# A change to a kernel

A Trainium2 kernel in Tile for eight cores. Each change is traced through the code before it is run; then its result is given, and at the end why.

## The inputs

From the reference program:

~~~python
kernel_name = 'mk_seq_preln_d1_jaxref_r8_cb44a8'
~~~

The reference program's inputs, by name, type and shape, before any split over the cores:

~~~text
L0_attn_x: bfloat16 [4, 1024, 128]
L0_attn_Wq: bfloat16 [128, 128]
L0_attn_bq: bfloat16 [128]
L0_attn_Wk: bfloat16 [128, 128]
L0_attn_bk: bfloat16 [128]
L0_attn_Wv: bfloat16 [128, 128]
L0_attn_bv: bfloat16 [128]
L0_attn_Wo: bfloat16 [128, 128]
L0_attn_bo: bfloat16 [128]
L0_attn_m: bfloat16 [16]
L0_ffn_router_w: bfloat16 [16, 128]
L0_ffn_gate_up_proj: bfloat16 [16, 128, 256]
L0_ffn_down_proj: bfloat16 [16, 128, 128]
L0_ffn_shared_gate_w: bfloat16 [512, 128]
L0_ffn_shared_up_w: bfloat16 [512, 128]
L0_ffn_shared_down_w: bfloat16 [128, 512]
~~~

## The kernel

This version passes the check below.

~~~python
import math
import ml_dtypes
import numpy as np
import concourse.bass as bass
from concourse import mybir
from concourse.libnrt import PhysicalAddress, logical_to_physical_core_id
from concourse.replica_groups import get_dma_mask_from_physical
F32 = mybir.dt.float32
BF16 = mybir.dt.bfloat16
FP16 = mybir.dt.float16
I16 = mybir.dt.int16
AF = mybir.ActivationFunctionType
ALU = mybir.AluOpType
AX = mybir.AxisListType
POOL = mybir.EngineType.Pool
CAP = 72
NE = 16
SCL = float(2 ** 36)
HLN = 18.0 * math.log(2.0)
def input_shard_spec():
    return {"L0_attn_x": (("core_a", "core_b"), "hbm", None)}
def _consts():
    i = np.arange(128)
    blk = (i[:, None] // 8 == i[None, :] // 8).astype(np.float64)
    upper = 1.0 * (i[:, None] < i[None, :]) - 8192.0 * np.eye(128)
    ones = np.ones((128, 128))
    iota_e = np.tile(512.0 * np.arange(16.0), (128, 4))
    first = np.concatenate([np.eye(128), np.eye(128) - 1.0 / 128.0], axis=1)
    rest = np.concatenate([blk, upper, ones, iota_e], axis=1)
    return first.astype(ml_dtypes.bfloat16), rest.astype(ml_dtypes.bfloat16)
def _slotcodes():
    p = np.arange(128)[:, None]
    c = np.arange(8)[None, :]
    main = 512 * (2 * c + p // 64) + p % 64
    extra = 512 * (p // 8) + 64 + p % 8
    return (np.concatenate([main, extra], axis=1) - 8192).astype(np.float32)
def kernel(tc, ins, outs):
    nc = tc.nc
    ET = mybir.EngineType
    with (
        tc.sbuf_pool(name="w", bufs=1) as wp,
        tc.sbuf_pool(name="s", bufs=1) as sp,
        tc.sbuf_pool(name="rot", bufs=3) as rp,
        tc.psum_pool(name="ps", bufs=6) as pp,
        tc.psum_pool(name="pf", bufs=1) as pf,
        tc.manual_schedule(engines={ET.PE, ET.Activation, ET.DVE, ET.SP, ET.Pool}),
    ):
        _emit(tc, ins, outs, wp, sp, rp, pp, pf)
def _emit(tc, ins, outs, wp, sp, rp, pp, pf):
    nc = tc.nc
    x = ins["L0_attn_x"]
    out = outs[0]
    g = [list(range(8))]
    kw = dict(start=False, stop=True, skip_group_check=True)
    k0 = dict(start=True, stop=False, skip_group_check=True)
    def J(j, w=128):
        return slice(j * w, j * w + w)
    def row(n):
        return ins[n][:].rearrange("(o f) -> o f", o=1)
    def ps(dt=F32):
        return pp.tile([128, 512 if dt == F32 else 1024], dt, name="ps")
    def v4(t):
        return t[:].rearrange("p (a b) -> p a b", a=4)
    c1, c2 = _consts()
    cstA = wp.tile([128, 256], BF16, name="cstA")
    ident, cen = cstA[:, 0:128], cstA[:, 128:256]
    xt = sp.tile([128, 4, 128], BF16, name="xt")
    cst = wp.tile([128, c2.shape[1]], BF16, name="cst")
    wkqv = wp.tile([128, 3, 128], BF16, name="wkqv")
    bkqv = wp.tile([128, 3, 128], BF16, name="bkqv")
    brow = wp.tile([1, 128], BF16, name="brow")
    mrow = wp.tile([1, 16], BF16, name="mrow")
    wo = wp.tile([128, 128], BF16, name="wo")
    rw = wp.tile([16, 128], BF16, name="rw")
    sg = wp.tile([128, 4, 128], BF16, name="sg")
    su = wp.tile([128, 4, 128], BF16, name="su")
    sd = wp.tile([128, 512], BF16, name="sd")
    wgu = [wp.tile([128, 8, 256], BF16, name=f"wgu{h}") for h in range(2)]
    wd = wp.tile([128, NE, 128], BF16, name="wd")
    scode = wp.tile([128, 9], F32, name="scode")
    nc.sync.dma_start(out=xt[:], in_=x[0].rearrange("(p j) f -> p j f", j=4))
    nc.scalar.dma_start(out=cstA[:], in_=nc.inline_tensor(c1, name="ctab")[:])
    nc.sync.dma_start(out=wkqv[:, 0, :], in_=ins["L0_attn_Wk"][:, :])
    nc.sync.dma_start(out=wkqv[:, 1, :], in_=ins["L0_attn_Wq"][:, :])
    nc.scalar.dma_start(out=bkqv[:, 0, :], in_=row("L0_attn_bk").broadcast_to([128, 128]))
    nc.sync.dma_start(out=wkqv[:, 2, :], in_=ins["L0_attn_Wv"][:, :])
    nc.scalar.preload_act_table_set("natural_log_exp_and_others")
    nc.sync.dma_start(out=bkqv[:, 2, :], in_=row("L0_attn_bv").broadcast_to([128, 128]))
    nc.sync.dma_start(out=bkqv[:, 1, :], in_=row("L0_attn_bq").broadcast_to([128, 128]))
    nc.gpsimd.dma_start(out=mrow[:], in_=row("L0_attn_m"))
    nc.gpsimd.dma_start(out=wo[:], in_=ins["L0_attn_Wo"][:, :])
    nc.gpsimd.dma_start(out=rw[:], in_=ins["L0_ffn_router_w"][:, :])
    nc.gpsimd.dma_start(out=brow[:], in_=row("L0_attn_bo"))
    nc.gpsimd.dma_start(out=scode[:], in_=nc.inline_tensor(_slotcodes(), name="stab")[:])
    nc.sync.dma_start(out=cst[:], in_=nc.inline_tensor(c2, name="ctab2")[:])
    nc.sync.dma_start(out=sd[:], in_=ins["L0_ffn_shared_down_w"][:, :])
    nc.sync.dma_start(out=sg[:], in_=ins["L0_ffn_shared_gate_w"][:, :].rearrange("(p c) h -> p c h", c=4))
    nc.sync.dma_start(out=su[:], in_=ins["L0_ffn_shared_up_w"][:, :].rearrange("(p c) h -> p c h", c=4))
    blk, upper, ones = (cst[:, J(i)] for i in range(3))
    irow = cst[0:1, 384:448]
    pid = nc.sync.partition_id()
    dmy = wp.tile([128, 128], BF16, name="dmy")
    nc.vector.memset(dmy[:], 0.0)
    eps = wp.tile([128, 4], F32, name="eps")
    for i, v in enumerate((1e-5, 1e-19, HLN, 0.0)):
        nc.vector.memset(eps[:, i:i + 1], v)
    orow = wp.tile([1, 512], BF16, name="orow")
    nc.vector.memset(orow[:], 1.0)
    recv = sp.tile([128, 2, 8, 256], BF16, name="recv")
    srecv = sp.tile([128, 128], FP16, name="srecv")
    fins = [pf.tile([128, 512], F32, name="fina"), pf.tile([128, 512], F32, name="finb")]
    def fin(j):
        return fins[j % 2][:, J(j // 2)]
    def warm(n, w=4):
        for _ in range(n):
            nc.tensor.matmul(fins[0][:, 0:w * 128].rearrange("p (a b) -> p a b", a=w), lhsT=dmy[:],
                             rhs=dmy[:].unsqueeze(1).broadcast_to([128, w, 128]), start=True, stop=True)
    def hold(b, n, w=3):
        for _ in range(n):
            nc.tensor.matmul(fins[b][:, 0:w * 128].rearrange("p (a b) -> p a b", a=w), lhsT=dmy[:],
                             rhs=dmy[:].unsqueeze(1).broadcast_to([128, w, 128]), **kw)
    warm(6)
    p_xT = ps(BF16)
    for j in range(4):
        nc.tensor.transpose(p_xT[:, J(j)], xt[:, j, :], ident)
    xT = sp.tile([128, 512], BF16, name="xT")
    p_cw = ps()
    cw = wp.tile([128, 384], FP16, name="cw")
    nc.tensor.matmul(p_cw[:, 0:128], lhsT=cen, rhs=wkqv[:, 0, :], **k0)
    p_cw2 = ps()
    nc.tensor.matmul(p_cw2[:, 0:128], lhsT=cen, rhs=wkqv[:, 1, :], **k0)
    st6 = sp.tile([128, 4, 6], F32, name="st6")
    mv = sp.tile([128, 4, 2], F32, name="mv")
    for j in range(4):
        nc.vector.bn_stats(out=st6[:, j, :], in_=xt[:, j, :])
    for j in range(4):
        nc.vector.bn_aggr(out=mv[:, j, :], in_=st6[:, j, :])
    lnv = sp.tile([128, 4], F32, name="lnv")
    std = sp.tile([128, 4], F32, name="std")
    rs1 = sp.tile([128, 4], F32, name="rs1")
    nc.vector.tensor_copy(out=xT[:], in_=p_xT[:, 0:512])
    nc.scalar.activation(lnv[:], mv[:, :, 1], AF.Ln, bias=eps[:, 0:1])
    nc.scalar.copy(cw[:, 0:128], p_cw[:, 0:128])
    nc.scalar.activation(std[:], lnv[:], AF.Exp, scale=0.5, bias=eps[:, 3:4])
    em = sp.tile([1, 16], F32, name="em")
    nc.gpsimd.tensor_scalar(out=em[:], in0=mrow[:], scalar1=-1.0, scalar2=80.0, op0=ALU.mult, op1=ALU.min)
    nc.scalar.activation(em[:], em[:], AF.Exp, bias=eps[0:1, 3:4])
    nc.gpsimd.tensor_scalar(out=em[:], in0=em[:], scalar1=1.0, scalar2=None, op0=ALU.add)
    nc.scalar.activation(rs1[:], lnv[:], AF.Exp, scale=-0.5, bias=eps[:, 3:4])
    dgs = sp.tile([128, 4, 128], FP16, name="dgs")
    for j in range(4):
        nc.vector.tensor_scalar(out=dgs[:, j, :], in0=ident, scalar1=std[:, j:j + 1], scalar2=None, op0=ALU.mult)
    nc.vector.reciprocal(out=em[:], in_=em[:])
    p_v, p_k, p_q = ps(), ps(), ps()
    ss = sp.tile([128, 4, 16], F32, name="ss")
    sq = sp.tile([128, 4, 16, 8], F32, name="sq")
    rk = sp.tile([128, 4, 16], F32, name="rk")
    kn = sp.tile([128, 4, 128], FP16, name="kn")
    vv = sp.tile([128, 4, 128], FP16, name="vv")
    woT = wp.tile([128, 144], BF16, name="woT")
    rhl = wp.tile([128, 2, 16], BF16, name="rhl")
    boc = wp.tile([128, 1], BF16, name="boc")
    wox = wp.tile([128, 144], FP16, name="wox")
    box = wp.tile([1, 144], FP16, name="box")
    def proj_w(p, i):
        for j in range(4):
            nc.tensor.matmul(p[:, J(j)], lhsT=xT[:, J(j)], rhs=cw[:, J(i)], start=(j == 0), stop=False, skip_group_check=True)
    def proj_b(p, i):
        for j in range(4):
            nc.tensor.matmul(p[:, J(j)], lhsT=dgs[:, j, :], rhs=bkqv[:, i, :], **kw)
    warm(1, 2)
    proj_w(p_k, 0)
    nc.tensor.matmul(p_cw2[:, 128:256], lhsT=cen, rhs=wkqv[:, 2, :], **kw)
    nc.scalar.copy(cw[:, 128:384], p_cw2[:, 0:256])
    rs12 = sp.tile([128, 4], F32, name="rs12")
    nc.gpsimd.tensor_scalar(out=rs12[:], in0=rs1[:], scalar1=1e12, scalar2=None, op0=ALU.mult)
    dgr = sp.tile([128, 4, 128], FP16, name="dgr")
    for j in range(4):
        nc.gpsimd.tensor_scalar(out=dgr[:, j, :], in0=ident, scalar1=rs1[:, j:j + 1], scalar2=64.0, op0=ALU.mult, op1=ALU.mult)
    proj_b(p_k, 0)
    for h in range(2):
        nc.scalar.activation(sq[:, J(h, 2)].rearrange("p a b c -> p (a b c)"), p_k[:, J(h, 256)], AF.Square)
    dgf = dgs[:].rearrange("p a b -> p (a b)")
    nc.tensor.matmul(p_q[:], lhsT=cw[:, J(1)], rhs=xT[:], **k0)
    nc.tensor.matmul(p_q[:], lhsT=bkqv[:, 1, :], rhs=dgf, **kw)
    sqq = sp.tile([128, 512], BF16, name="sqq")
    nc.scalar.activation(sqq[:], p_q[:], AF.Square)
    proj_w(p_v, 2)
    proj_b(p_v, 2)
    p_t = ps(BF16)
    nc.tensor.transpose(p_t[:, 0:128], wo[:], ident)
    nc.tensor.transpose(p_t[:, 128:144], rw[:], ident[0:16, 0:16])
    for h in range(2):
        nc.vector.tensor_reduce(out=ss[:, J(h, 2)], in_=sq[:, J(h, 2)], axis=AX.X, op=ALU.add)
    nc.scalar.activation(rk[:], ss[:], AF.Ln, scale=SCL, bias=eps[:, 1:2])
    nc.vector.tensor_copy(out=woT[:], in_=p_t[:, 0:144])
    nc.scalar.activation(rk[:], rk[:], AF.Exp, scale=-0.5, bias=eps[:, 2:3])
    nc.scalar.activation(em[:], em[:], AF.Exp, scale=-math.log(1024.0), bias=eps[0:1, 3:4])
    em8 = sp.tile([1, 16, 8], FP16, name="em8")
    nc.gpsimd.tensor_copy(out=em8[:], in_=em[:].unsqueeze(2).broadcast_to([1, 16, 8]))
    p_ss = fins[1]
    nc.tensor.matmul(p_ss[:], lhsT=blk, rhs=sqq[:], start=True, stop=True)
    p_r, p_t2 = ps(), ps(BF16)
    for i, src in enumerate((sg, su)):
        for c in range(4):
            nc.tensor.transpose(p_t2[:, (4 * i + c) * 128:(4 * i + c + 1) * 128], src[:, c, :], ident)
    nc.tensor.matmul(p_r[:, 0:16], lhsT=cen, rhs=woT[:, 128:144], **k0)
    nc.tensor.matmul(p_r[:, 16:17], lhsT=brow[:], rhs=orow[:, 0:1], **kw)
    nc.tensor.matmul(p_r[:, 20:21], lhsT=em8[:].rearrange("p a b -> p (a b)"), rhs=orow[:, 0:1], **kw)
    for h in range(2):
        nc.vector.tensor_tensor(out=vv[:, J(h, 2)], in0=p_v[:, J(h, 256)].rearrange("p (a b) -> p a b", a=2),
                                in1=rs1[:, J(h, 2)].unsqueeze(2).broadcast_to([128, 2, 128]), op=ALU.mult)
    nc.vector.tensor_tensor(out=rk[:], in0=rk[:], in1=rs12[:].unsqueeze(2).broadcast_to([128, 4, 16]), op=ALU.min)
    rq = sp.tile([128, 512], F32, name="rq")
    nc.scalar.activation(rq[:], p_ss[:], AF.Ln, scale=SCL, bias=eps[:, 1:2])
    nc.scalar.activation(rq[:], rq[:], AF.Exp, scale=-0.5, bias=eps[:, 2:3])
    for h in range(2):
        nc.vector.tensor_tensor(
            out=kn[:, J(h, 2)].rearrange("p a (b c) -> p a b c", c=8),
            in0=p_k[:, J(h, 256)].rearrange("p (a b c) -> p a b c", a=2, c=8),
            in1=rk[:, J(h, 2)].unsqueeze(3).broadcast_to([128, 2, 16, 8]), op=ALU.mult)
    sdv = sd[:].rearrange("p (f c) -> p c f", c=4)
    for c in range(4):
        nc.tensor.transpose(p_t[:, 512 + c * 128:640 + c * 128], sdv[:, c, :], ident)
    sdT = wp.tile([128, 512], BF16, name="sdT")
    nc.scalar.copy(sdT[:], p_t[:, 512:1024])
    p_s = ps()
    warm(1, 3)
    for j in range(4):
        nc.tensor.matmul(p_s[:, 0:128], lhsT=vv[:, j, :], rhs=kn[:, j, :], start=(j == 0), stop=(j == 3), skip_group_check=True)
    p_sb = fins[0]
    nc.tensor.matmul(p_sb[:], lhsT=ones, rhs=dgr[:].rearrange("p a b -> p (a b)"), start=True, stop=True)
    msc = sp.tile([128, 1], F32, name="msc")
    nc.vector.tensor_copy(out=msc[:], in_=p_r[:, 20:21])
    nc.vector.tensor_copy(out=rhl[:, 0], in_=p_r[:, 0:16])
    nc.vector.tensor_copy(out=boc[:], in_=p_r[:, 16:17])
    nc.vector.tensor_tensor(out=rhl[:, 1], in0=p_r[:, 0:16], in1=rhl[:, 0], op=ALU.subtract)
    sT = sp.tile([128, 128], FP16, name="sT")
    nc.vector.scalar_tensor_tensor(out=sT[:], in0=p_s[:, 0:128], scalar=msc[:], in1=blk, op0=ALU.mult, op1=ALU.mult)
    with tc.collective(replica_groups=g, shared_outs=[srecv[:]], sems=1, alternate_barrier_sems=True) as cc:
        for arm in tc.SwitchCoreId([POOL], n=128):
            rank = arm.logical % 8
            src = int(arm) % 128
            dst = logical_to_physical_core_id(arm.logical - rank + (rank ^ 1))
            pa = PhysicalAddress.from_phys(dst, node_id=arm.node_id_4)
            mask = get_dma_mask_from_physical(src_phys=src, dst_phys=dst)
            cc.remote_dma(srecv[:], sT[:], remote_sem=cc.sems[0], pid=pa.pnc, routing_id=pa.rid,
                          dma_engine_mask=mask)
            smask = get_dma_mask_from_physical(src_phys=dst, dst_phys=src)
            cc.wait_inc(cc.sems[0], bin(smask).count("1"), acquire=[srecv[:]])
    iota = wp.tile([128, NE, CAP], I16, name="iota")
    nc.gpsimd.iota(iota[:], pattern=[[512, NE], [1, CAP]], base=-8192, channel_multiplier=0)
    nc.vector.memset(wgu[0][0:1, 0, 0:1], 0.0)
    for h in range(2):
        e0 = slice(8 * h, 8 * h + 8)
        nc.sync.dma_start(out=wgu[h][:], in_=ins["L0_ffn_gate_up_proj"][e0].rearrange("e h f -> h e f"))
    nc.sync.dma_start(out=wd[:], in_=ins["L0_ffn_down_proj"][:].rearrange("e f h -> f e h"))
    nc.vector.scalar_tensor_tensor(out=rq[:], in0=p_sb[:], scalar=1e12 / 64.0, in1=rq[:], op0=ALU.mult, op1=ALU.min)
    qn = sp.tile([128, 512], FP16, name="qn")
    nc.vector.tensor_tensor(out=qn[:], in0=p_q[:], in1=rq[:], op=ALU.mult)
    p_w = ps()
    nc.tensor.matmul(p_w[:, 0:128], lhsT=woT[:, 0:128], rhs=cen, **k0)
    for i in range(2):
        nc.tensor.matmul(p_w[:, 128:144], lhsT=woT[:, 0:128], rhs=rhl[:, i], **kw)
    nc.tensor.matmul(p_w[0:1, 144:272], lhsT=boc[:], rhs=cen, **kw)
    for i in range(2):
        nc.tensor.matmul(p_w[0:1, 272:288], lhsT=boc[:], rhs=rhl[:, i], **kw)
    nc.scalar.copy(wox[:], p_w[:, 0:144])
    nc.scalar.copy(box[:], p_w[0:1, 144:288])
    sgT = wp.tile([128, 512], BF16, name="sgT")
    suT = wp.tile([128, 512], BF16, name="suT")
    p_c, p_l, p_xc, p_cb, p_M = ps(), ps(), ps(), ps(), ps()
    l4 = p_l[:, 0:64].rearrange("p (a b) -> p a b", a=4)
    for j in range(4):
        for i in range(2):
            nc.tensor.matmul(l4[:, j], lhsT=xT[:, J(j)], rhs=rhl[:, i], start=(i + j == 0), stop=False, skip_group_check=True)
        nc.tensor.matmul(p_xc[:, J(j)], lhsT=xT[:, J(j)], rhs=cen, start=(j == 0), stop=False, skip_group_check=True)
    for i, lt in enumerate((sT, srecv)):
        nc.tensor.matmul(p_M[:, 0:144], lhsT=lt[:], rhs=wox[:], start=(i == 0), stop=(i == 1), skip_group_check=True)
        nc.tensor.matmul(p_M[:, 144:272], lhsT=lt[:], rhs=wo[:], **kw)
    mm = sp.tile([128, 272], FP16, name="mm")
    nc.scalar.copy(sgT[:], p_t2[:, 0:512])
    nc.scalar.copy(mm[:, 0:144], p_M[:, 0:144])
    nc.scalar.copy(mm[:, 144:272], p_M[:, 144:272])
    nc.scalar.copy(suT[:], p_t2[:, 512:1024])
    nc.tensor.matmul(l4, lhsT=orow[:, 0:128], rhs=box[:, 128:144].unsqueeze(1).broadcast_to([1, 4, 16]), **kw)
    nc.tensor.matmul(v4(p_xc), lhsT=orow[:, 0:128], rhs=box[:, 0:128].unsqueeze(1).broadcast_to([1, 4, 128]), **kw)
    for j in range(4):
        nc.tensor.matmul(l4[:, j], lhsT=qn[:, J(j)], rhs=mm[:, 128:144], **kw)
    for j in range(4):
        nc.tensor.matmul(p_xc[:, J(j)], lhsT=qn[:, J(j)], rhs=mm[:, 0:128], **kw)
    nc.tensor.matmul(p_c[:, 0:64], lhsT=orow[:, 0:128], rhs=irow, **k0)
    for h in range(2):
        nc.tensor.matmul(fins[h][:, 0:256].rearrange("p (a b) -> p a b", a=2), lhsT=orow[:, 0:128],
                         rhs=brow[:].unsqueeze(1).broadcast_to([1, 2, 128]), **k0)
    def b16(t):
        return t[:].unsqueeze(2).broadcast_to([128, 4, 16])
    mx = sp.tile([128, 4], F32, name="mx")
    nc.vector.tensor_reduce(out=mx[:], in_=l4, axis=AX.X, op=ALU.max)
    ohr = sp.tile([128, 4, 16], BF16, name="ohr")
    nc.vector.tensor_tensor(out=ohr[:], in0=l4, in1=b16(mx), op=ALU.is_ge)
    nc.tensor.matmul(p_c[:, 0:64], lhsT=upper, rhs=ohr[:].rearrange("p a b -> p (a b)"), **kw)
    for j in range(3):
        nb = 3 - j
        nc.tensor.matmul(p_c[:, 16 * (j + 1):64].rearrange("p (a b) -> p a b", a=nb), lhsT=ones,
                         rhs=ohr[:, j:j + 1, :].broadcast_to([128, nb, 16]), **kw)
    hold(1, 5)
    var2 = sp.tile([128, 4], F32, name="var2")
    for j in range(4):
        sq2 = rp.tile([128, 128], BF16, name="sq2")
        nc.scalar.activation(sq2[:], p_xc[:, J(j)], AF.Square, accum_out=var2[:, j:j + 1])
    rs2 = sp.tile([128, 4], F32, name="rs2")
    nc.scalar.activation(rs2[:], var2[:], AF.Ln, scale=1.0 / 128.0, bias=eps[:, 0:1])
    nc.scalar.activation(rs2[:], rs2[:], AF.Exp, scale=-0.5, bias=eps[:, 3:4])
    xc = sp.tile([128, 4, 128], BF16, name="xc")
    code = sp.tile([128, 4], F32, name="code")
    nc.vector.tensor_reduce(out=code[:], in_=p_c[:, 0:64].rearrange("p (a b) -> p a b", a=4), axis=AX.X, op=ALU.min)
    pt = sp.tile([128, 4, NE * CAP], BF16, name="pt")
    iof = iota[:].rearrange("p a b -> p (a b)")
    xcs = sp.tile([128, 4, 128], BF16, name="xcs")
    z = sp.tile([128, 4], F32, name="z")
    codeh = sp.tile([128, 2, 4], FP16, name="codeh")
    def build_p(j):
        nc.vector.tensor_scalar(out=pt[:, j, :], in0=iof, scalar1=code[:, j:j + 1], scalar2=None, op0=ALU.is_equal)
    def build_x(j):
        nc.vector.tensor_scalar(out=xcs[:, j, :], in0=xc[:, j, :], scalar1=z[:, j:j + 1], scalar2=None, op0=ALU.mult)
    build_p(0)
    nc.vector.tensor_copy(out=codeh[:, 0], in_=code[:])
    build_p(1)
    nc.vector.tensor_tensor(out=codeh[:, 1], in0=code[:], in1=codeh[:, 0], op=ALU.subtract)
    nc.vector.scalar_tensor_tensor(out=z[:], in0=mx[:], scalar=-1.0, in1=rs2[:], op0=ALU.mult, op1=ALU.mult)
    nc.scalar.activation(xc[:, 0, :], p_xc[:, J(0)], AF.Copy, scale=rs2[:, 0:1])
    nc.scalar.activation(z[:], z[:], AF.Exp, bias=eps[:, 3:4])
    for j in range(1, 4):
        nc.scalar.activation(xc[:, j, :], p_xc[:, J(j)], AF.Copy, scale=rs2[:, j:j + 1])
    build_p(2)
    nc.vector.tensor_scalar(out=z[:], in0=z[:], scalar1=3e38, scalar2=1.0, op0=ALU.min, op1=ALU.add)
    nc.vector.reciprocal(out=z[:], in_=z[:])
    for j in range(3):
        build_x(j)
    build_p(3)
    build_x(3)
    for j in range(4):
        for i in range(2):
            nc.tensor.matmul(p_cb[:, J(j)], lhsT=codeh[:, i, j:j + 1].broadcast_to([128, 128]), rhs=ident,
                             start=(i + j == 0), stop=(i + j == 4), skip_group_check=True)
    hold(1, 3)
    cb = sp.tile([128, 512], I16, name="cb")
    p_x2 = ps(BF16)
    x2T = sp.tile([128, 512], BF16, name="x2T")
    groups = [(0, 6), (6, 12), (12, 16)]
    shg = {}
    def shared_mm(c):
        pg, pu = ps(), ps()
        nc.tensor.matmul(pg[:], lhsT=sgT[:, J(c)], rhs=x2T[:], start=True, stop=True)
        nc.tensor.matmul(pu[:], lhsT=suT[:, J(c)], rhs=x2T[:], start=True, stop=True)
        shg[c] = (pg, pu)
    def shared_silu(c):
        pg, pu = shg[c]
        sl = rp.tile([128, 512], BF16, name="sl")
        nc.scalar.activation(sl[:], pg[:], AF.Silu)
        shg[c] = (sl, pu)
    def shared_mul(c):
        sl, pu = shg[c]
        av = rp.tile([128, 512], BF16, name="av")
        nc.vector.tensor_tensor(out=av[:], in0=sl[:], in1=pu[:], op=ALU.mult)
        shg[c] = av
    def shared_down(c, js=range(4)):
        for j in js:
            nc.tensor.matmul(fin(j), lhsT=shg[c][:, J(j)], rhs=sdT[:, J(c)], **kw)
    pds = {}
    def dispatch(gi, js):
        a, b = groups[gi]
        n = (b - a) * CAP
        if gi not in pds:
            pds[gi] = ps()
        for j in js:
            nc.tensor.matmul(pds[gi][:, 0:n], lhsT=xcs[:, j, :], rhs=pt[:, j, a * CAP:b * CAP], start=(j == 0), stop=(j == 3))
    xds = {}
    def xdcopy(gi, eng):
        a, b = groups[gi]
        n = (b - a) * CAP
        xd = rp.tile([128, 432], BF16, name="xd")
        if eng == 0:
            nc.scalar.copy(xd[:, 0:n], pds[gi][:, 0:n])
        else:
            nc.vector.tensor_copy(out=xd[:, 0:n], in_=pds[gi][:, 0:n])
        xds[gi] = xd
    rg = {}
    def routed_mm(gi):
        a, b = groups[gi]
        pg, pu = ps(), ps()
        for e in range(a, b):
            s = slice((e - a) * CAP, (e - a + 1) * CAP)
            nc.tensor.matmul(pg[:, s], lhsT=wgu[e // 8][:, e % 8, 0:128], rhs=xds[gi][:, s], start=True, stop=True)
            nc.tensor.matmul(pu[:, s], lhsT=wgu[e // 8][:, e % 8, 128:256], rhs=xds[gi][:, s], start=True, stop=True)
        rg[gi] = (pg, pu)
    ar = sp.tile([128, NE, CAP], BF16, name="ar")
    def routed_silu(gi):
        a, b = groups[gi]
        n = (b - a) * CAP
        pg, pu = rg[gi]
        sl = rp.tile([128, 512], BF16, name="rsl")
        nc.scalar.activation(sl[:, 0:n], pg[:, 0:n], AF.Silu)
        rg[gi] = (sl, pu)
    def routed_mul(gi):
        a, b = groups[gi]
        ne = b - a
        n = ne * CAP
        sl, pu = rg[gi]
        sl3 = sl[:, 0:n].rearrange("p (e s) -> p e s", s=CAP)
        pu3 = pu[:, 0:n].rearrange("p (e s) -> p e s", s=CAP)
        nc.vector.tensor_tensor(out=ar[:, a:b, :], in0=sl3, in1=pu3, op=ALU.mult)
    ys = {}
    def routed_down(gi):
        a, b = groups[gi]
        py = ps()
        for i in range(b - a):
            e = a + i
            nc.tensor.matmul(py[64 * (e % 2):64 * (e % 2) + 64, J(i // 2)], lhsT=ar[:, e, 0:64], rhs=wd[:, e, :],
                             start=True, stop=True)
        ys[gi] = py
    def ycopy(gi):
        a, b = groups[gi]
        yy = rp.tile([128, 384], BF16, name="yy")
        n = (b - a) * 64
        nc.scalar.copy(yy[:, 0:n], ys[gi][:, 0:n])
        ys[gi] = yy
    def extra_down():
        p_y = ps()
        for e in range(NE):
            nc.tensor.matmul(p_y[:, 8 * e:8 * e + 8], lhsT=wd[:, e, :], rhs=ar[:, e, 64:72], start=(e == 0),
                             stop=(e == NE - 1), skip_group_check=True)
        yx = sp.tile([128, 128], BF16, name="yx")
        nc.scalar.copy(yx[:], p_y[:, 0:128])
        return yx
    def extra_turn(yx):
        p_y = ps(BF16)
        nc.tensor.transpose(p_y[:, 0:128], yx[:], ident)
        ye = sp.tile([128, 128], BF16, name="ye")
        nc.scalar.copy(ye[:], p_y[:, 0:128])
        return ye
    pc = sp.tile([128, 9, 512], BF16, name="pc")
    def combine_mat(c):
        eng = nc.gpsimd if c >= 5 else nc.vector
        eng.tensor_scalar(out=pc[:, c, :], in0=cb[:], scalar1=scode[:, c:c + 1], scalar2=None, op0=ALU.is_equal)
    def combine(gi, js=range(4)):
        a, b = groups[gi]
        for i in range((b - a) // 2):
            for j in js:
                nc.tensor.matmul(fin(j), lhsT=pc[:, a // 2 + i, J(j)], rhs=ys[gi][:, J(i)], **kw)
    nc.scalar.preload_act_table_set("silu_and_others")
    for gi in range(3):
        dispatch(gi, [0])
    for j in range(4):
        nc.tensor.transpose(p_x2[:, J(j)], xc[:, j, :], ident)
    nc.scalar.copy(x2T[:], p_x2[:, 0:512])
    nc.scalar.copy(cb[:], p_cb[:])
    for c in range(5, 9):
        combine_mat(c)
    for gi in range(3):
        dispatch(gi, [1])
    shared_mm(0)
    shared_silu(0)
    combine_mat(0)
    for j in range(2, 4):
        for gi in range(3):
            dispatch(gi, [j])
    shared_mul(0)
    xdcopy(0, 0)
    xdcopy(1, 1)
    xdcopy(2, 0)
    shared_down(0)
    routed_mm(0)
    routed_silu(0)
    routed_mm(1)
    routed_silu(1)
    combine_mat(1)
    routed_mul(0)
    routed_mm(2)
    routed_silu(2)
    routed_mul(1)
    routed_mul(2)
    for j in range(4):
        nc.tensor.matmul(fin(j), lhsT=qn[:, J(j)], rhs=mm[:, 144:272], **kw)
        nc.tensor.matmul(fin(j), lhsT=xT[:, J(j)], rhs=ident, **kw)
    shared_mm(1)
    shared_silu(1)
    routed_down(0)
    ycopy(0)
    shared_mm(2)
    shared_silu(2)
    shared_mul(1)
    routed_down(1)
    ycopy(1)
    combine_mat(2)
    shared_mul(2)
    shared_mm(3)
    shared_silu(3)
    routed_down(2)
    yx = extra_down()
    ycopy(2)
    combine_mat(3)
    shared_mul(3)
    combine_mat(4)
    combine(0, [0, 1])
    ye = extra_turn(yx)
    ob = sp.tile([128, 4, 128], BF16, name="ob")
    def finish(j, eng):
        nc.tensor.matmul(fin(j), lhsT=pc[:, 8, J(j)], rhs=ye[:], **kw)
        shared_down(3, [j])
        if eng == 0:
            nc.vector.tensor_copy(out=ob[:, j, :], in_=fin(j))
        else:
            nc.scalar.copy(ob[:, j, :], fin(j))
    def prep(j):
        shared_down(1, [j])
        combine(1, [j])
        shared_down(2, [j])
        combine(2, [j])
    prep(0)
    finish(0, 0)
    prep(1)
    finish(1, 1)
    for j in range(2, 4):
        combine(0, [j])
        prep(j)
        finish(j, j % 2)
    with tc.collective(replica_groups=g, shared_outs=[recv[:]], sems=4, alternate_barrier_sems=True) as cc:
        for arm in tc.SwitchCoreId([POOL], n=128):
            rank = arm.logical % 8
            base = arm.logical - rank
            me = int(arm) % 128
            p0 = logical_to_physical_core_id(base)
            if rank == 0:
                cc.wait_entry_barrier(synchronizes=[recv[:]])
                tot = 0
                for r in range(1, 8):
                    s = logical_to_physical_core_id(base + r)
                    tot += bin(get_dma_mask_from_physical(src_phys=s, dst_phys=p0)).count("1")
                for j in range(4):
                    cc.wait_inc(cc.sems[j], tot, acquire=[recv[:, j // 2]])
            else:
                pa = PhysicalAddress.from_phys(p0, node_id=arm.node_id_4)
                for j in range(4):
                    cc.remote_dma(recv[:, j // 2, rank, J(j % 2)], ob[:, j], remote_sem=cc.sems[j], pid=pa.pnc, routing_id=pa.rid,
                                  dma_engine_mask=get_dma_mask_from_physical(src_phys=me, dst_phys=p0))
    of = out[:, :, :].rearrange("b (h p c j) f -> p c (b h) (j f)", h=2, c=2, j=2)
    with tc.If(pid < 1):
        for c in range(2):
            nc.sync.dma_start(out=of[:, c, 0], in_=ob[:, 2 * c:2 * c + 2].rearrange("p a b -> p (a b)"))
            nc.sync.dma_start(out=of[:, c, 1:8], in_=recv[:, c, 1:8])
~~~

## The check

Each version is built for the chip and then run in the instruction-level simulator with its race detector on. The run must end, and the outputs must be finite and agree with the reference within bounds. A version can fail by a data race, a semaphore race, a deadlock, NaN or inf, wrong values, a read of memory that it has not written, or a refusal by the build. The simulator fills memory that was never written with NaN and refuses most reads of bytes that still belong to an earlier tile. Tile gives a tile its slot at its first write; tiles of one tag take their slots in the order in which the code first writes them, while other ready work may be reordered; a deadlock over slots is found when the kernel is built.

## Change 1, to the kernel above

~~~diff
--- before.py
+++ after.py
@@ -225,7 +225,6 @@
     sdT = wp.tile([128, 512], BF16, name="sdT")
     nc.scalar.copy(sdT[:], p_t[:, 512:1024])
     p_s = ps()
-    warm(1, 3)
     for j in range(4):
         nc.tensor.matmul(p_s[:, 0:128], lhsT=vv[:, j, :], rhs=kn[:, j, :], start=(j == 0), stop=(j == 3), skip_group_check=True)
     p_sb = fins[0]
@@ -271,10 +270,14 @@
     suT = wp.tile([128, 512], BF16, name="suT")
     p_c, p_l, p_xc, p_cb, p_M = ps(), ps(), ps(), ps(), ps()
     l4 = p_l[:, 0:64].rearrange("p (a b) -> p a b", a=4)
+    def x1c(j):
+        return p_xc[:, J(j)] if j < 2 else fins[1][:, J(j)]
+    nc.tensor.matmul(fins[1][:, 0:256].rearrange("p (a b) -> p a b", a=2), lhsT=orow[:, 0:128],
+                     rhs=brow[:].unsqueeze(1).broadcast_to([1, 2, 128]), **k0)
     for j in range(4):
         for i in range(2):
             nc.tensor.matmul(l4[:, j], lhsT=xT[:, J(j)], rhs=rhl[:, i], start=(i + j == 0), stop=False, skip_group_check=True)
-        nc.tensor.matmul(p_xc[:, J(j)], lhsT=xT[:, J(j)], rhs=cen, start=(j == 0), stop=False, skip_group_check=True)
+        nc.tensor.matmul(x1c(j), lhsT=xT[:, J(j)], rhs=cen, start=(j == 0), stop=False, skip_group_check=True)
     for i, lt in enumerate((sT, srecv)):
         nc.tensor.matmul(p_M[:, 0:144], lhsT=lt[:], rhs=wox[:], start=(i == 0), stop=(i == 1), skip_group_check=True)
         nc.tensor.matmul(p_M[:, 144:272], lhsT=lt[:], rhs=wo[:], **kw)
@@ -284,15 +287,16 @@
     nc.scalar.copy(mm[:, 144:272], p_M[:, 144:272])
     nc.scalar.copy(suT[:], p_t2[:, 512:1024])
     nc.tensor.matmul(l4, lhsT=orow[:, 0:128], rhs=box[:, 128:144].unsqueeze(1).broadcast_to([1, 4, 16]), **kw)
-    nc.tensor.matmul(v4(p_xc), lhsT=orow[:, 0:128], rhs=box[:, 0:128].unsqueeze(1).broadcast_to([1, 4, 128]), **kw)
+    for t in (p_xc[:, 0:256], fins[1][:, 256:512]):
+        nc.tensor.matmul(t.rearrange("p (a b) -> p a b", a=2), lhsT=orow[:, 0:128],
+                         rhs=box[:, 0:128].unsqueeze(1).broadcast_to([1, 2, 128]), **kw)
     for j in range(4):
         nc.tensor.matmul(l4[:, j], lhsT=qn[:, J(j)], rhs=mm[:, 128:144], **kw)
     for j in range(4):
-        nc.tensor.matmul(p_xc[:, J(j)], lhsT=qn[:, J(j)], rhs=mm[:, 0:128], **kw)
+        nc.tensor.matmul(x1c(j), lhsT=qn[:, J(j)], rhs=mm[:, 0:128], **kw)
     nc.tensor.matmul(p_c[:, 0:64], lhsT=orow[:, 0:128], rhs=irow, **k0)
-    for h in range(2):
-        nc.tensor.matmul(fins[h][:, 0:256].rearrange("p (a b) -> p a b", a=2), lhsT=orow[:, 0:128],
-                         rhs=brow[:].unsqueeze(1).broadcast_to([1, 2, 128]), **k0)
+    nc.tensor.matmul(fins[0][:, 0:256].rearrange("p (a b) -> p a b", a=2), lhsT=orow[:, 0:128],
+                     rhs=brow[:].unsqueeze(1).broadcast_to([1, 2, 128]), **k0)
     def b16(t):
         return t[:].unsqueeze(2).broadcast_to([128, 4, 16])
     mx = sp.tile([128, 4], F32, name="mx")
@@ -304,11 +308,15 @@
         nb = 3 - j
         nc.tensor.matmul(p_c[:, 16 * (j + 1):64].rearrange("p (a b) -> p a b", a=nb), lhsT=ones,
                          rhs=ohr[:, j:j + 1, :].broadcast_to([128, nb, 16]), **kw)
-    hold(1, 5)
+    hold(0, 4)
     var2 = sp.tile([128, 4], F32, name="var2")
     for j in range(4):
-        sq2 = rp.tile([128, 128], BF16, name="sq2")
-        nc.scalar.activation(sq2[:], p_xc[:, J(j)], AF.Square, accum_out=var2[:, j:j + 1])
+        sq2 = sp.tile([128, 128], BF16, name=f"sq2{j}")
+        if j < 2:
+            nc.scalar.activation(sq2[:], x1c(j), AF.Square, accum_out=var2[:, j:j + 1])
+        else:
+            nc.vector.scalar_tensor_tensor(out=sq2[:], in0=x1c(j), scalar=1.0, in1=x1c(j), op0=ALU.mult, op1=ALU.mult,
+                                           accum_out=var2[:, j:j + 1])
     rs2 = sp.tile([128, 4], F32, name="rs2")
     nc.scalar.activation(rs2[:], var2[:], AF.Ln, scale=1.0 / 128.0, bias=eps[:, 0:1])
     nc.scalar.activation(rs2[:], rs2[:], AF.Exp, scale=-0.5, bias=eps[:, 3:4])
@@ -326,25 +334,26 @@
         nc.vector.tensor_scalar(out=xcs[:, j, :], in0=xc[:, j, :], scalar1=z[:, j:j + 1], scalar2=None, op0=ALU.mult)
     build_p(0)
     nc.vector.tensor_copy(out=codeh[:, 0], in_=code[:])
-    build_p(1)
-    nc.vector.tensor_tensor(out=codeh[:, 1], in0=code[:], in1=codeh[:, 0], op=ALU.subtract)
     nc.vector.scalar_tensor_tensor(out=z[:], in0=mx[:], scalar=-1.0, in1=rs2[:], op0=ALU.mult, op1=ALU.mult)
-    nc.scalar.activation(xc[:, 0, :], p_xc[:, J(0)], AF.Copy, scale=rs2[:, 0:1])
+    nc.scalar.activation(xc[:, 0, :], x1c(0), AF.Copy, scale=rs2[:, 0:1])
     nc.scalar.activation(z[:], z[:], AF.Exp, bias=eps[:, 3:4])
     for j in range(1, 4):
-        nc.scalar.activation(xc[:, j, :], p_xc[:, J(j)], AF.Copy, scale=rs2[:, j:j + 1])
-    build_p(2)
+        nc.scalar.activation(xc[:, j, :], x1c(j), AF.Copy, scale=rs2[:, j:j + 1])
+    nc.vector.tensor_tensor(out=codeh[:, 1], in0=code[:], in1=codeh[:, 0], op=ALU.subtract)
+    build_p(1)
     nc.vector.tensor_scalar(out=z[:], in0=z[:], scalar1=3e38, scalar2=1.0, op0=ALU.min, op1=ALU.add)
     nc.vector.reciprocal(out=z[:], in_=z[:])
-    for j in range(3):
-        build_x(j)
+    build_x(0)
+    build_x(1)
+    build_p(2)
+    build_x(2)
     build_p(3)
     build_x(3)
     for j in range(4):
         for i in range(2):
             nc.tensor.matmul(p_cb[:, J(j)], lhsT=codeh[:, i, j:j + 1].broadcast_to([128, 128]), rhs=ident,
                              start=(i + j == 0), stop=(i + j == 4), skip_group_check=True)
-    hold(1, 3)
+    hold(0, 2)
     cb = sp.tile([128, 512], I16, name="cb")
     p_x2 = ps(BF16)
     x2T = sp.tile([128, 512], BF16, name="x2T")
@@ -501,9 +510,9 @@
     yx = extra_down()
     ycopy(2)
     combine_mat(3)
+    combine_mat(4)
     shared_mul(3)
-    combine_mat(4)
-    combine(0, [0, 1])
+    combine(0, [0, 1, 2])
     ye = extra_turn(yx)
     ob = sp.tile([128, 4, 128], BF16, name="ob")
     def finish(j, eng):
@@ -523,7 +532,8 @@
     prep(1)
     finish(1, 1)
     for j in range(2, 4):
-        combine(0, [j])
+        if j == 3:
+            combine(0, [j])
         prep(j)
         finish(j, j % 2)
     with tc.collective(replica_groups=g, shared_outs=[recv[:]], sems=4, alternate_barrier_sems=True) as cc:
~~~

### Trace

1. The diff, hunk by hunk.
 - `warm(1, 3)` before the `p_s` loop goes. It wrote zeros to `fins[0][:, 0:384]`.
 - `x1c(j)` is new: `p_xc[:, J(j)]` for j = 0, 1; `fins[1][:, J(j)]` for j = 2, 3 (columns 256:512). The `brow` seed of `fins[1][:, 0:256]` moves ahead of the `l4` loop, and the `cen` matmuls write `x1c(j)`.
 - The `box` matmul splits into two of width 256, the `qn` matmuls go to `x1c(j)`, and the late `brow` seed remains only for `fins[0]`.
 - `hold(1, 5)` becomes `hold(0, 4)`. `sq2` becomes four tiles of `sp`; j = 2, 3 use a VectorE `scalar_tensor_tensor` with `accum_out`.
 - `build_p`, `codeh`, `build_x` are reordered; the `xc` copies read `x1c(j)`; `hold(1, 3)` becomes `hold(0, 2)`.
 - `combine_mat(4)` moves before `shared_mul(3)`; `combine(0, ...)` takes j = 2 early; the tail loop keeps it only for j = 3.

2. Removed `warm`. Does anything read its zeros? The next write of `fins[0]` is `p_sb` with `start=True` over all 512 columns. Nothing in between reads the bank, so only PE activity is lost.

3. Columns of `fins[1]`. `fin(j)` is `fins[j % 2][:, J(j // 2)]`: fin(1) is columns 0:128 and fin(3) is 128:256. `x1c(2)` is 256:384 and `x1c(3)` is 384:512. They are disjoint.

4. Written-bits of `fins[1]`. Before the seed the bank holds `p_ss`, written by `start=True`, all bits set. The moved seed uses `**k0`, so start=True on columns 0:256. By the Trainium skill's page on PSUM, such a matmul clears the bits of the whole 2 KiB bank in the quadrants written, here all four. Then j = 2 and j = 3 run `cen` with `start=(j == 0)`, which is False: bits clear, so they overwrite. The `box` and `qn` matmuls then add. The seed's own bits on 0:256 stay set, and no later `start=True` hits `fins[1]`, since the late seed is on `fins[0]`. The sums are right.

5. Bits of `p_xc`. j = 0 starts, j = 1 overwrites into cleared columns, and `box` covers 0:256 alone. Columns 256:512 are never written; does something read them? All three former readers now go through `x1c`, so no.

6. Does the earlier seed overtake the reader of `p_ss`? The reader is `nc.scalar.activation(rq[:], p_ss[:], AF.Ln, ...)`, written earlier in the code, and both touch one tile, so the write gets a dependency on that read. That activation waits for nothing later on PE.

7. `hold(0, 4)` and `hold(0, 2)`. They write `fins[0][:, 0:384]` with start=False after the `fins[0]` seed. Columns 0:256 gain zero, and 256:384 have clear bits and take zero. fin(0) and fin(2) are unharmed.

8. The new square. For j = 2 the call is `nc.vector.scalar_tensor_tensor(out=sq2[:], in0=x1c(j), scalar=1.0, in1=x1c(j), op0=ALU.mult, op1=ALU.mult, accum_out=var2[:, j:j + 1])`. Memory of each operand: `out` is SBUF bf16, `accum_out` SBUF fp32, scalar an immediate, `in0` = `fins[1][:, 256:384]` in PSUM, `in1` the same slice in PSUM. For j = 3 both are `fins[1][:, 384:512]`. So two tensor inputs come from PSUM in one VectorE instruction.

9. Is that legal? The Trainium skill's PSUM page allows a VectorE instruction at most one tensor input from PSUM; given two, the chip reads the second as zeros without an error. The exceptions are pointer scalars and the match-value pairs, neither of which this is. Could the same address in both inputs be one stream? `in0` and `in1` are separate tensor operands, and the rule grants no exemption for equal addresses.

10. Do earlier instructions share this pattern? The `sT` call has `in0=p_s` in PSUM, `in1=blk` in SBUF and a pointer scalar `msc` in SBUF. The `rq` call has `in0=p_sb` in PSUM and `in1=rq` in SBUF. `qn` and `kn` have one PSUM input each, and `rhl[:, 1]` subtracts an SBUF tile from `p_r`. Every one has at most one PSUM tensor; the two new instructions are the first with two.

11. Consequence if the instruction ran under the chip's rule: `var2[:, 2:4]` = 0, `rs2` = exp(-0.5 ln 1e-5) ≈ 316, and `xc` for those two column groups scaled by 316 rather than about 1/std. The values would be finite but wrong. If the builder enforces the rule, the build stops first. The printed lines do not show which; the violated rule itself is plain and static.

12. Order on the queues after the change. VectorE: `mx`, `ohr`, the two squares, `code`, `build_p(0)`, `codeh[:, 0]`, `z`. The squares wait for the `qn` matmuls, issued before any PE work that needs `ohr`. ScalarE's `rs2` waits for `var2` from VectorE, and VectorE's `z` waits for `rs2`; `var2` precedes both, so no cycle arises. `codeh[:, 1]` is written before the `p_cb` matmuls that read it. `xc[:, j]` precedes `build_x(j)` in code, and z's reciprocal precedes `build_x(0)`.

13. `combine(0, [0, 1, 2])` reads `pc` 0, 1, 2 and `ys[0]`; `combine_mat(0..2)` and `ycopy(0)` come earlier. j = 2 is added once, as the tail skips it, and j = 3 once. `combine_mat(4)` needs only `cb` and `scode`. No `ps` tile's first write is moved past another's, so slot order stands.

14. Space: `sq2` goes from three buffers to four of 256 bytes per partition, a small growth.

15. Weighing. Accumulation, ordering and the tail hold up. The fault is the two PSUM inputs in step 8, present on every schedule. This static operand violation is likely met while building, so refusal is the first forecast; wrong values from zeroed squares follow if the build lets it through.

Verdict before the run: the build refuses it (chance of passing: 14 in 100).

### Result

The version was refused by the build.

~~~text
AssertionError: scalar_tensor_tensor: in0 and in1 cannot both be in PSUM; an instruction reads at most one non-scalar input from PSUM (copy one to SBUF first)
~~~

## Trying a fix

Steps 8 and 9 found it: the refused `scalar_tensor_tensor` takes `x1c(j)`, a slice of `fins[1]` in PSUM, as both `in0` and `in1` for j = 2 and 3. One input needs an SBUF copy; step 10's survey found no other such call.

~~~diff
--- before.py
+++ after.py
@@ -316,5 +316,7 @@
             nc.scalar.activation(sq2[:], x1c(j), AF.Square, accum_out=var2[:, j:j + 1])
         else:
-            nc.vector.scalar_tensor_tensor(out=sq2[:], in0=x1c(j), scalar=1.0, in1=x1c(j), op0=ALU.mult, op1=ALU.mult,
+            xf = sp.tile([128, 128], F32, name=f"xf{j}")
+            nc.vector.tensor_copy(out=xf[:], in_=x1c(j))
+            nc.vector.scalar_tensor_tensor(out=sq2[:], in0=x1c(j), scalar=1.0, in1=xf[:], op0=ALU.mult, op1=ALU.mult,
                                            accum_out=var2[:, j:j + 1])
     rs2 = sp.tile([128, 4], F32, name="rs2")
~~~

Each square then reads one PSUM tensor and one fp32 SBUF copy of equal value, so the sum keeps its precision. The two copies add 1024 bytes per partition and precede their readers on VectorE, so no wait cycle arises. The remaining risk is a fault the refusal hid, such as how `accum_out` sums here or the written-bits of `fins[1]`; both look sound. Chance of passing: 84 in 100.

The patched version passed the check.

The pass confirms that an SBUF copy as `in1` satisfies the operand rule, and it bears out the forecast on `accum_out` and on the written-bits of `fins[1]` within the check's bounds; the patched version was not run on a chip. The patch cures the fault. The squares for j = 2 and 3 stay on VectorE, at the price of two copies there and 1024 bytes per partition.

## Why change 1 failed

The deciding rule is that a VectorE instruction takes at most one tensor input from PSUM. It comes from the Trainium skill's PSUM page, and the message states the same limit. Two names for one slice count as two inputs. Before the change these lines were safe because ScalarE's `AF.Square` squares a single tensor input.

On a chip. The build refuses this version, so no program exists and nothing reaches a chip.

The trace in hindsight. Steps 8, 9 and 10 decided it, and they hold. Step 11 left open whether the builder enforces the rule; the message settles that it does, and its other branch, `rs2` about 316, was not run. The findings on the written-bits of `fins[1]`, the `hold` columns and the `combine` order concern code that the patched version keeps, and its pass in the simulator agrees with them.

To carry over. When an elementwise step on a matmul result moves from ScalarE to a two-input VectorE instruction, trace each tensor operand to its pool; squaring a PSUM slice by naming it as both `in0` and `in1` counts as two PSUM inputs.
